# A change to a kernel

A Trainium2 kernel in raw Bass. Each change is traced through the code before it is run; then its result is given, and at the end why.

## The inputs

The reference program's inputs, by name, type and shape:

~~~text
x: float32 [1, 256, 512]
ctx_1024: float32 [1, 25088, 512]
L0_xattn_Wq: float32 [128, 512]
L0_xattn_bq: float32 [128]
L0_xattn_Wk: float32 [128, 512]
L0_xattn_bk: float32 [128]
L0_xattn_Wv: float32 [512, 512]
L0_xattn_bv: float32 [512]
L0_attn_W_kv_down: float32 [512, 128]
L0_attn_W_k_up: float32 [128, 512]
L0_attn_W_v_up: float32 [128, 512]
L0_attn_W_q: float32 [512, 512]
L0_attn_W_q_rope: float32 [512, 32]
L0_attn_W_k_rope: float32 [128, 32]
L0_attn_W_o: float32 [512, 512]
L0_ffn_gate_w: float32 [8, 512]
L0_ffn_wg: float32 [8, 512, 128]
L0_ffn_wu: float32 [8, 512, 128]
L0_ffn_wd: float32 [8, 128, 512]
~~~

## The kernel

This version passes the check below. Parts that the changes do not touch are left out, as marked.

~~~python
from contextlib import ExitStack
import concourse.bass as bass
from concourse import mybir
ALU = mybir.AluOpType
ACT = mybir.ActivationFunctionType
F32 = mybir.dt.float32
F32R = mybir.dt.float32r
BF16 = mybir.dt.bfloat16
U32 = mybir.dt.uint32
AX_X = mybir.AxisListType.X
P = 128
T = 256
D = 512
TILE = 2048
EPS = 1e-5
class Queues:
    def __init__(self, nc, ctx):
        self.nc, self.ctx = nc, ctx
        self.lists = {e: [] for e in ("sync", "scalar", "vector", "gpsimd", "tensor")}
        self.sems, self.count, self.seen = {}, {}, {}
    def put(self, eng, fn, waits=(), sig=None, inc=1):
        for m in waits:
            sem, value = m
            if self.seen.get((eng, sem), 0) < value:
                self.seen[(eng, sem)] = value
                self.lists[eng].append(("wait", self.sems[sem], value))
        if sig is None:
            self.lists[eng].append(("do", fn, None, 0))
            return None
        if sig not in self.sems:
            self.sems[sig] = self.ctx.enter_context(self.nc.semaphore("s_" + sig))
            self.count[sig] = 0
        self.count[sig] += inc
        self.lists[eng].append(("do", fn, self.sems[sig], inc))
        return sig, self.count[sig]
    def dma(self, eng, dst, src, sig, waits=()):
        return self.put(eng, lambda e: e.dma_start(dst, src), waits, sig, 16)
    def play(self, eng, e):
        for item in self.lists[eng]:
            if item[0] == "wait":
                e.wait_ge(item[1], item[2])
            else:
                ins = item[1](e)
                if item[2] is not None:
                    ins.then_inc(item[2], item[3])
def program(nc, x, ctxn, ctxt, wkt, wqt, wvt, bqk, bv, kvd, kup, vup, wq, qrope, krope, wo, gate, wg, wu, wd,
            cossin, ident, mask, iota, out):
    NB = ctxn.shape[0] // D
    SC = 1.0 / float(P) ** 0.5
    with ExitStack() as ctx:
        q = Queues(nc, ctx)
        put, dma = q.put, q.dma
        def sb(name, shape, dt=F32):
            return ctx.enter_context(nc.sbuf_tensor(name, shape, dt))
        def several(name, n, shape, dt=F32):
            with ExitStack() as group:
                return [group.enter_context(nc.sbuf_tensor(f"{name}{i}", shape, dt)) for i in range(n)]
        def once(name, shape, dt=F32):
            with nc.sbuf_tensor(name, shape, dt) as t:
                return t
        ps = [ctx.enter_context(nc.psum_tensor(f"ps{i}", [P, 1024], F32)) for i in range(4)]
        def bank(i):
            return ps[i // 2][:, 512 * (i % 2):512 * (i % 2) + 512]
        bqk_s = sb("bqk_s", [P, 2])
        id_s = sb("id_s", [P, P])
        x_s = sb("x_s", [P, 2, D])
        h_s = sb("h_s", [P, 2, D])
        yTh = once("yTh", [P, 4, T], F32R)
        hT = sb("hT", [P, 4, T])
# ... lines 70 to 85 left out
        kvd_s = sb("kvd_s", [P, 4, P])
# ... lines 87 to 105 left out
        def sm(name, shape, dt=F32):
            return stream.enter_context(nc.sbuf_tensor(name, shape, dt))
        rawt = sm("rawt", [P, TILE])
        rawn = sm("rawn", [P, TILE])
        th = sm("th", [P, TILE], F32R)
        tl = sm("tl", [P, TILE], F32R)
# ... lines 112 to 118 left out
        wkh = sm("wkh", [P, 512], F32R)
        wkl = sm("wkl", [P, 512], F32R)
# ... lines 121 to 127 left out
        wq_s = proj.enter_context(nc.sbuf_tensor("wq_s", [P, 4, D], F32))
# ... lines 129 to 140 left out
        def sa(name, shape, dt=F32):
            return att.enter_context(nc.sbuf_tensor(name, shape, dt))
        ckv = sa("ckv", [P, T])
        v_s = sa("v_s", [P, 2, D])
        qa = sa("qa", [P, 8, T])
        ka = sa("ka", [P, 8, T])
        rtx = ExitStack()
        rt = rtx.enter_context(nc.sbuf_tensor("rt", [32, 6, T], F32))
# ... lines 149 to 158 left out
        DX = [dma("sync", x_s[:, r, :], xr[:, r, :], f"dx{r}") for r in range(2)]
        DWK = dma("scalar", wk_s[:], wkt, "dwk")
        DID = dma("scalar", id_s[:], ident, "did")
        wq0 = zf
        DBK = dma("scalar", bqk_s[:], bqk, "dbk")
        ctn = ctxn.rearrange("(b p j) d -> b p (j d)", p=P, j=4)
        HALF = (slice(0, TILE // 2), slice(TILE // 2, TILE))
        n_rd, t_rd, n_ld, t_ld = {}, {}, {}, {}
        wst = h_s[:].rearrange("p a b -> p (a b)")
        def raw_t(b):
            return raw1 if b == 1 else rawt
        def load_t(b, k):
            old = [] if b < 2 else t_rd[0, k] if b == 2 else t_rd[b - 1, k]
            t_ld[b, k] = dma("sync", raw_t(b)[:, HALF[k]], ctxt[b][:, HALF[k]], f"dt{k}{'b' if b == 1 else ''}", old)
        KW = {}
        def raw_n(b, k):
            return wst if (b, k) == (1, 1) else rawn[:, HALF[k]]
        def load_n(b, k):
            old = [] if b == 0 else hm if (b, k) == (1, 1) else n_rd[0, 1] if (b, k) == (2, 1) else n_rd[b - 1, k]
            n_ld[b, k] = dma("sync", raw_n(b, k), ctn[b][:, HALF[k]], "dn1b" if (b, k) == (1, 1) else f"dn{k}", old)
        for k in range(2):
            load_t(0, k)
        DWQ = dma("sync", wq0[:, 0:512], wqt, "dwq")
        for k in range(2):
            load_t(1, k)
        for k in range(2):
            load_n(0, k)
        Th, Tl, Nh, Nl, KP, KPH, KPL, S, ZF, ZH, ZL, AV, ZA = ({} for _ in range(13))
        def split_t(b, k):
            n = HALF[k]
            free = [] if b == 0 else [KW[0], Tl[0, k]] if b == 1 else [KP[b - 1]]
            Th[b, k] = put("scalar", lambda e: e.activation(th[:, n], raw_t(b)[:, n], ACT.Copy), [t_ld[b, k], *free], "th")
            return lambda: split_tl(b, k)
        def split_tl(b, k):
            n = HALF[k]
            Tl[b, k] = put("vector", lambda e: e.tensor_tensor(tl[:, n], raw_t(b)[:, n], th[:, n], ALU.subtract),
                           [t_ld[b, k], Th[b, k]] + ([KP[0]] if b == 1 else []), "tl")
            t_rd[b, k] = [Th[b, k], Tl[b, k]]
            if b == 0:
                load_t(2, k)
            elif 2 <= b < NB - 1:
                load_t(b + 1, k)
        def split_n(b, k, later=False):
            n, s_ = HALF[k], b % 2
            av = [AV[b - 2]] if b >= 2 else [m for k_ in range(2) for m in t_rd[1, k_]] if b else []
            Nh[b, k] = put("scalar", lambda e: e.activation(nh[s_][:, n], raw_n(b, k), ACT.Copy), [n_ld[b, k]] + av, "nh")
            def low():
                Nl[b, k] = put("vector", lambda e: e.tensor_tensor(nl[s_][:, n], raw_n(b, k), nh[s_][:, n], ALU.subtract),
                               [n_ld[b, k], Nh[b, k]] + av, "nl")
                n_rd[b, k] = [Nh[b, k], Nl[b, k]]
                if (b, k) == (0, 1):
                    load_n(2, 1)
                elif b + 1 < NB and (b, k) != (1, 1):
                    load_n(b + 1, k)
            return low if later else low()
        WZ = put("gpsimd", lambda e: e.memset(wz[:], 0.0), (), "wz")
        for k in range(14):
            put("tensor", lambda e: e.matmul(bank(7), wz[:, 0:P], wz[:], start=True, stop=True), [WZ])
        Z0 = put("gpsimd", lambda e: e.memset(zacc[:], 0.0), (), "pz")
        ONE = put("gpsimd", lambda e: e.memset(one_s[:], 1.0), (), "pz")
        SQ0 = put("vector", lambda e: e.memset(sq[:], 1.0), (), "sq0")
        WARM = [put("scalar", lambda e: e.activation(sq[0:1, 1:2], sq[0:1, 0:1], ACT.Sqrt), [SQ0], "lnw")]
        WKH = put("scalar", lambda e: e.activation(wkh[:], wk_s[:], ACT.Copy), [DWK], "wkh")
        def stat(k, n=2):
            return st[:, k:k + n]
# ... lines 224 to 233 left out
        m = put("vector", lambda e: e.reciprocal(stat(26), stat(24)), [m], "ln")
        def first_keys(w, t, c, wait, opens=False, mark=None):
            n = slice(512 * c, 512 * c + 512)
            return put("tensor", lambda e: e.matmul(bank(0), w[:, c * P:(c + 1) * P], t[:, n], start=opens,
                                                    stop=mark == "kp"), wait, mark)
        def first_rows(r):
            h = put("vector", lambda e: e.tensor_scalar(h_s[:, r, :], x_s[:, r, :], mv[:, r, 0:1], stat(26 + r, 1),
                                                        ALU.subtract, ALU.mult), [m], "lnh")
            for k in range(4):
                f = put("tensor", lambda e, k=k: e.transpose(bank(6 + r)[:, k * P:(k + 1) * P],
                                                             h_s[:, r, k * P:(k + 1) * P], id_s[:]),
                        [h, DID], "lnt" if k == 3 else None)
            return f
        low_t = [split_t(0, k) for k in range(2)]
        hm = [first_rows(0)]
        for c in range(2):
            first_keys(wkh, th, c, [WKH, Th[0, 0]], opens=c == 0)
        hm.append(first_rows(1))
        WK = put("vector", lambda e: e.tensor_tensor(wkl[:], wk_s[:], wkh[:], ALU.subtract), [WKH], "wkl")
        for c in range(2):
            first_keys(wkl, th, c, [WK])
        load_n(1, 1)
        tp = [bank(6 + r).rearrange("p (c n) -> p c n", c=4) for r in range(2)]
        hm = [put("scalar", lambda e: e.activation(hT[:, :, 0:P], tp[0], ACT.Copy, scale=2.0), [hm[0]], "lne_a"),
              put("vector", lambda e: e.tensor_scalar(hT[:, :, P:T], tp[1], 2.0, None, ALU.mult), [hm[1]], "lne_v")]
        put("scalar", lambda e: e.activation(sq[0:1, 6:7], sq[0:1, 0:1], ACT.Sigmoid), [SQ0], "sgw")
        for low in low_t:
            low()
        for c in range(4):
            QP_PE = put("tensor", lambda e, c=c: e.matmul(bank(6)[:, 0:T], wq0[:, c * P:(c + 1) * P], hT[:, c, :],
                                                          start=(c == 0), stop=(c == 3)), hm + [DWQ], "qp" if c == 3 else None)
        for c in range(2, 4):
            first_keys(wkh, th, c, [Th[0, 1]])
        for c in range(2, 4):
            KW[0] = first_keys(wkl, th, c, [], mark="kw" if c == 3 else None)
        for c in range(4):
            KP[0] = first_keys(wkh, tl, c, [Tl[0, c // 2]], mark="kp" if c == 3 else None)
        def keys(b, steps=range(3)):
            passes = [(wkh, th), (wkl, th), (wkh, tl)]
            for i in steps:
                w, t = passes[i]
                for c in range(4):
                    tH, tL = Th[b, c // 2], Tl[b, c // 2]
                    wait = [WKH, tH] + [KPL[k] for k in (b - 2,) if k in KPL] if i == 0 else \
                        [WK] if i == 1 else [tL]
                    KP[b] = put("tensor", lambda e, w=w, t=t, c=c, i=i: e.matmul(
                        bank(b % 2), w[:, c * P:(c + 1) * P], t[:, c * 512:(c + 1) * 512],
                        start=(i == 0 and c == 0), stop=(i == 2 and c == 3)), wait, "kp" if (i, c) == (2, 3) else None)
        def key_parts(b):
            KPH[b] = put("scalar", lambda e: e.activation(kph[:], bank(b % 2), ACT.Identity, bias=bqk_s[:, 1:2]),
                         [KP[b], DBK] + ([S[b - 1]] if b else []), "kph")
            KPL[b] = put("vector", lambda e: e.scalar_tensor_tensor(
                out=kpl[:], in0=bank(b % 2), scalar=bqk_s[:, 1:2], in1=kph[:],
                op0=ALU.add, op1=ALU.subtract), [KPH[b]], "kpl")
        def scores(b):
            turns = [(j, i) for j in range(4) for i in range(3)] if b else [(j, i) for i in range(3) for j in range(4)]
            for j, i in turns:
                o = bank(2 + j // 2)[:, T * (j % 2):T * (j % 2) + T]
                js = slice(j * P, (j + 1) * P)
                k, w = [(kph, qph), (kph, qpl), (kpl, qph)][i]
                wait = [[KPH[b], QPH], [QP], [KPL[b]]][i] + [ZF[k] for k in (b - 1,) if k in ZF]
                m = put("tensor", lambda e, o=o, js=js, k=k, w=w, i=i, j=j: e.matmul(
                    o, k[:, js], w[:], start=(i == 0 and j % 2 == 0), stop=(i == 2 and j % 2 == 1)), wait,
                    "s" if (i == 2 and j % 2) else None)
                if (i, j % 2) == (2, 1):
                    S[b, j // 2] = m
            S[b] = m
        def weights(b):
            for g in range(2):
                gs = slice(512 * g, 512 * g + 512)
                m = put("scalar", lambda e, g=g, gs=gs: e.activation(zf[:, gs], bank(2 + g), ACT.Sigmoid, scale=SC),
                        [S[b, g]] + ([ZL[b - 1], ZA[b - 1]] if b else [QP_PE]), "zf")
            ZF[b] = m
            av = [AV[b - 2]] if b >= 2 else []
            ZH[b] = put("scalar", lambda e: e.activation(zh[b % 2][:], zf[:], ACT.Copy), [ZF[b]] + av, "zh")
            ZL[b] = put("vector", lambda e: e.tensor_tensor(zl[b % 2][:], zf[:], zh[b % 2][:], ALU.subtract), [ZH[b]] + av, "zl")
        def weight_sum(b):
            ZA[b] = put("vector", lambda e: e.tensor_tensor(zacc[:], zacc[:], zf[:], ALU.add),
                        [ZF[b], Z0] + ([ZA[b - 1]] if b else []), "za")
        def values(b, js=range(4), rs=(0, 1), sig="av"):
            n_h, n_l = nh[b % 2], nl[b % 2]
            two = [(j, r) for j in (0, 1) for r in rs]
            passes = [(zh[b % 2], n_h), (zl[b % 2], n_h), (zh[b % 2], n_l)]
            if b == 0:
                turns = [(j, r, i) for i in (0, 2, 1) for j, r in two] + [(j, r, i) for j in (2, 3) for r in rs for i in range(3)]
            elif len(rs) == 1 and js[0] == 0:
                turns = [(j, rs[0], i) for i in (0, 2, 1) for j in js[:2]] + [(j, rs[0], i) for j in js[2:] for i in range(3)]
            else:
                turns = []
                for j in js:
                    turns += [(j, r, i) for i in (0, 2, 1) for r in rs] if j == 0 else \
                        [(j, r, i) for r in rs for i in range(3)]
            for j, r, i in turns:
                z, n = passes[i]
                nH, nL = Nh[b, j // 2], Nl[b, j // 2]
                wait = {0: [ZH[b], nH], 1: [ZL[b]], 2: [nL]}[i]
                AV[b] = put("tensor", lambda e, z=z, n=n, i=i, j=j, r=r: e.matmul(
                    bank(4 + r), z[:, j * T + r * P:j * T + r * P + P], n[:, j * D:(j + 1) * D],
                    start=(b == 0 and i == 0 and j == 0), stop=(b == NB - 1 and i == 2 and j == 3)),
                    wait, sig if (j, r, i) == (3, rs[-1], 2) else None)
            return AV[b]
        low_t = [split_t(1, 0)]
        QPH = put("scalar", lambda e: e.activation(qph[:], bank(6)[:, 0:T], ACT.Identity, bias=bqk_s[:, 0:1]),
                  [QP_PE, DBK], "qph")
        QP = put("vector", lambda e: e.scalar_tensor_tensor(
            out=qpl[:], in0=bank(6)[:, 0:T], scalar=bqk_s[:, 0:1], in1=qph[:], op0=ALU.add, op1=ALU.subtract),
            [QPH], "qpl")
        key_parts(0)
        low_t.append(split_t(1, 1))
        for low in low_t:
            low()
        split_n(0, 0)
        late = [(kvd_s[:], kvd), (qr_s[:], qrope), (kr_s[:], krope), (kup_s[:], kup),
                (vup_s[:], vup), (gate_s[:], gate), (cs_s[:], cossin), (mk_s[:], mask), (io_s[:], iota), (bv_s[:], bv)]
        def flat(t):
            return t.rearrange("p a b -> p (a b)")
        ups = [tuple(flat(t[:, 2 * k:2 * k + 2]) for t in (wvt, wvh, wvl)) for k in range(2)]
        ups += [tuple(flat(t[:, c]) for t in m) for m in ((wg, wgh, wgl), (wu, wuh, wul)) for c in range(4)]
        UP, DUP = [], []
        def up_load(i):
            DUP.append(dma("sync", wst, ups[i][0], "dup", UP[-1:]))
        def up_split(i):
            _, hi, lo = ups[i]
            m = put("scalar", lambda e: e.activation(hi, wst, ACT.Copy), DUP[-1:], "uph")
            UP.append(put("vector", lambda e: e.tensor_tensor(lo, wst, hi, ALU.subtract), [m], "upl"))
        for b in range(NB):
            if b < NB - 1:
                scores(b)
                weights(b)
                keys(b + 1)
                if b == 0:
                    split_n(0, 1)
                weight_sum(b)
                key_parts(b + 1)
                for k in range(2):
                    if b + 2 < NB:
                        split_t(b + 2, k)()
                for k in range(2):
                    split_n(b + 1, k)
                if b >= 2 and late:
                    LATE = dma("sync", *late.pop(0), "dlate")
                elif b >= 16 and b % 2 and len(UP) < len(ups):
                    up_split(len(UP))
                if b >= 15 and b % 2 and len(DUP) < len(ups):
                    up_load(len(DUP))
                if b == NB - 3:
                    DWQ2 = dma("sync", wq_s[:], wq, "dwq2", t_rd[NB - 1, 0] + t_rd[NB - 1, 1] + [n_ld[NB - 1, 1]])
                if b == NB - 2:
                    DWO = dma("sync", wo_s[:], wo, "dwo", n_rd[NB - 1, 0] + n_rd[NB - 1, 1])
                    DWD = [dma("sync", wds[k][:], wd[:, 2 * k:2 * k + 2, :].rearrange("p a b -> p (a b)"), f"dwd{k}",
                               [KP[NB - 1]]) for k in range(2)]
            if b < NB - 2:
                values(b)
        last = NB - 1
        values(last - 1, rs=(0,))
        scores(last)
        weights(last)
        weight_sum(last)
        ZS = put("vector", lambda e: e.tensor_reduce(zsum[:], zacc[:].rearrange("p (j n) -> p n j", j=4), AX_X, ALU.add),
                 [ZA[last]], "zs")
        values(last - 1, (0, 1, 2), (1,))
        DONE = [values(last, rs=(0,), sig="av0")]
        values(last - 1, (3,), (1,))
        x1, y_s, yT = x_s, h_s, hT
        def half(r):
            return slice(r * P, r * P + P)
        def transposes(src, r, bk, wait, sig):
            for k in range(4):
                m = put("tensor", lambda e, k=k: e.transpose(bank(bk)[:, k * P:(k + 1) * P],
                                                             src[:, r, k * P:(k + 1) * P], id_s[:]),
                        wait, sig if k == 3 else None)
            return m
        def chunks(bk):
            return bank(bk).rearrange("p (c n) -> p c n", c=4)
        def table(fn):
            put("scalar", lambda e: e.activation(sq[0:1, 1:2], sq[0:1, 0:1], fn), [SQ0], None)
        def sum_out(r):
            return put("scalar", lambda e: e.activation(y_s[:, r, :], bank(4 + r), ACT.Copy), [DONE[r]], "ya")
        def sum_turned(r, bk, mark):
            hi = put("scalar", lambda e: e.activation(yTh[:, :, half(r)], chunks(bk), ACT.Copy), [mark], "yt_e")
            lo = put("vector", lambda e: e.tensor_tensor(yTl[:, :, half(r)], chunks(bk), yTh[:, :, half(r)], ALU.subtract),
                     [hi, ZS], "yt_l")
            return hi, lo
        def project_v(r, bk, wait):
            hi, lo = YT[r]
            for i, (t, w, mark) in enumerate(((yTh, wvh, hi), (yTh, wvl, hi), (yTl, wvh, lo))):
                for c in range(4):
                    m = put("tensor", lambda e, t=t, w=w, c=c, i=i: e.matmul(
                        bank(bk), t[:, c, half(r)], w[:, c, :], start=(i == 0 and c == 0), stop=(i == 2 and c == 3)),
                        [mark, UP[1], *wait], "xp" if (i, c) == (2, 3) else None)
            return m
        def split_o(k):
            n = slice(2 * k, 2 * k + 2)
            hi = put("scalar", lambda e: e.activation(flat(woh[:, n]), flat(wo_s[:, n]), ACT.Copy), [DWO], "woh")
            return lambda: put("vector", lambda e: e.tensor_tensor(flat(wol[:, n]), flat(wo_s[:, n]), flat(woh[:, n]),
                                                                   ALU.subtract), [hi], "wol")
        def col(r, k, n=1):
            return st[:, 32 * r + k:32 * r + k + n]
        def norm_stats(r, bk, wait):
            X = put("vector", lambda e: e.tensor_tensor(x1[:, r, :], bank(bk), x1[:, r, :], ALU.add), wait, "x1")
            m = put("vector", lambda e: e.bn_stats(col(r, 0, 6), x1[:, r, :]), [X], "ln")
            m = put("vector", lambda e: e.bn_aggr(col(r, 8, 2), col(r, 0, 6)), [m], "ln")
            m = put("vector", lambda e: e.tensor_scalar(col(r, 12), col(r, 9), EPS, None, ALU.add), [m], "ln")
            return X, put("scalar", lambda e: e.activation(col(r, 14), col(r, 12), ACT.Sqrt), [m], "lnq")
        def norm_rows(r, mark):
            m = put("vector", lambda e: e.reciprocal(col(r, 16), col(r, 14)), [mark], "ln")
            m = put("vector", lambda e: e.scalar_tensor_tensor(
                out=col(r, 18), in0=col(r, 12), scalar=col(r, 16), in1=col(r, 14), op0=ALU.mult, op1=ALU.add), [m], "ln")
            m = put("vector", lambda e: e.reciprocal(col(r, 20), col(r, 18)), [m], "ln")
            return put("vector", lambda e: e.tensor_scalar(h_s[:, r, :], x1[:, r, :], col(r, 8), col(r, 20),
                                                           ALU.subtract, ALU.mult), [m], "lnh")
        table(ACT.Sqrt)
        YA = sum_out(0)
        m = transposes(y_s, 0, 6, [YA], "yt")
        YT = [sum_turned(0, 6, m)]
        values(last, (0,), (1,))
        for r in range(2):
            m = put("tensor", lambda e, r=r: e.matmul(bank(0)[:, r:r + 1], zsum[:, half(r)], one_s[:],
                                                      start=True, stop=True), [ZS, ONE, KPL[last]], "zs1" if r else None)
        XM = [project_v(0, 2, [ZF[last]])]
        low_o = [split_o(k) for k in range(2)]
        ZR = put("vector", lambda e: e.tensor_copy(zcol[:], bank(0)[:, 0:2]), [m], "zr")
        for r in range(2):
            XB = put("vector", lambda e, r=r: e.scalar_tensor_tensor(
                out=x_s[:, r, :], in0=bv_s[:], scalar=zcol[:, r:r + 1], in1=x_s[:, r, :], op0=ALU.mult, op1=ALU.add),
                [ZR, LATE], "xb")
        low_o[0]()
        DONE.append(values(last, (1, 2, 3), (1,), sig="av1"))
        X1, RS = [None, None], [None, None]
        X1[0], RS[0] = norm_stats(0, 2, [XM[0], XB])
        YB = [put("scalar", lambda e, w=w: e.activation(y_s[:, 1, w], bank(5)[:, w], ACT.Copy), [DONE[1]], "ya")
              for w in (slice(0, T), slice(T, D))]
        HN = [norm_rows(0, RS[0])]
        for k in range(4):
            m = put("tensor", lambda e, k=k: e.transpose(bank(7)[:, k * P:(k + 1) * P], y_s[:, 1, k * P:(k + 1) * P],
                                                         id_s[:]), [YB[k // 2]], "yt" if k == 3 else None)
        n = transposes(h_s, 0, 0, [HN[0], ZR], "lnt")
        YT.append(sum_turned(1, 7, m))
        HT = [put("vector", lambda e: e.tensor_scalar(hT[:, :, half(0)], chunks(0), 2.0, None, ALU.mult), [n], "lne_v")]
        WOL = low_o[1]()
        XM.append(project_v(1, 3, []))
        def project(psum, weights_of, rows, wait, sig):
            for c in range(4):
                m = put("tensor", lambda e, c=c: e.matmul(psum, weights_of(c), hT[:, c, rows], start=(c == 0),
                                                          stop=(c == 3)), wait, sig if c == 3 else None)
            return m
        CKV, QR, KR, KT, VT = ({} for _ in range(5))
        def latents(r, b_c, b_q, b_k, b_v, wait):
            n = half(r)
            m = project(bank(b_c)[:, 0:P], lambda c: kvd_s[:, c, :], n, [HT[r], *wait], "ck")
            CKV[r] = put("scalar", lambda e: e.activation(ckv[:, n], bank(b_c)[:, 0:P], ACT.Copy), [m], "ckv")
            QR[r] = project(bank(b_q)[:, 0:P], lambda c: qr_s[:, c, :], n, [X1[r], YT[1][0]], "qr")
            KR[r] = put("tensor", lambda e: e.matmul(bank(b_c)[:, 0:P], kr_s[:], ckv[:, n], start=True, stop=True),
                        [CKV[r]], "kr")
            for t in range(4):
                KT[r] = put("tensor", lambda e, t=t: e.matmul(bank(b_k)[:, P * t:P * t + P], kup_s[:, P * t:P * t + P],
                                                              ckv[:, n], start=(t == 0), stop=(t == 3)), [X1[r]],
                            "k" if t == 3 else None)
            values_up(r, b_v, 0)
        def values_up(r, b_v, k):
            w = slice(T * k, T * k + T)
            VT[r] = put("tensor", lambda e: e.matmul(bank(b_v)[:, w], ckv[:, half(r)], vup_s[:, w], start=k == 0, stop=k == 1),
                        [], "v" if k else None)
        ROT, KA, QA, VE = {}, {}, {}, {}
        def turned(which, r, bk, mark):
            n, k = half(r), 3 * which
            put("vector", lambda e: e.tensor_tensor(rt[:, k, n], bank(bk)[0:32, 0:P], cs_s[0:32, n], ALU.mult), [mark], "rt")
            m = put("vector", lambda e: e.tensor_tensor(rt[:, k + 1, n], bank(bk)[32:64, 0:P], cs_s[32:64, n], ALU.mult),
                    [], "rt")
            return put("vector", lambda e: e.tensor_tensor(rt[:, k + 2, n], rt[:, k, n], rt[:, k + 1, n], ALU.add), [m], "rt")
        def spread(which, r, dst, mark):
            n, k = half(r), 3 * which
            for u in range(2):
                ROT[which, r] = put("vector", lambda e, u=u: e.tensor_copy(
                    dst[64 * u + 32:64 * u + 64, :, n], rt[:, k + 2:k + 3, n].to_broadcast([32, 8, P])), [mark], "ro")
        def k_copies(r, bk):
            src = bank(bk).rearrange("p (t n) -> p t n", t=4)
            for i in range(4):
                KA[r] = put("scalar", lambda e, i=i: e.activation(
                    ka[64 * (i % 2):64 * (i % 2) + 32, i // 2::2, half(r)], src[32 * i:32 * i + 32], ACT.Copy), [KT[r]], "ka")
        def q_copies(g, mark, src, slots):
            done = []
            for i in range(4):
                d, b = qa[64 * (i % 2):64 * (i % 2) + 32, slots(i), :], src[32 * i:32 * i + 32]
                if i % 2:
                    done.append(put("vector", lambda e, b=b, d=d: e.tensor_copy(d, b), [mark], "qav"))
                else:
                    done.append(put("scalar", lambda e, b=b, d=d: e.activation(d, b, ACT.Copy), [mark], "qaa"))
            QA[g] = done
        def query(t, o, wait):
            return project(o, lambda c: wq_s[:, c, P * t:P * t + P], slice(0, T), wait, "q")
        latents(0, 1, 2, 4, 6, [])
        X1[1], RS[1] = norm_stats(1, 3, [XM[1]])
        k_copies(0, 4)
        HN.append(norm_rows(1, RS[1]))
        m = transposes(h_s, 1, 0, [HN[1], HT[0]], "lnt")
        values_up(0, 6, 1)
        VE[0] = put("scalar", lambda e: e.activation(v_s[:, 0, :], bank(6), ACT.Copy), [VT[0]], "ve_a")
        HT.append(put("vector", lambda e: e.tensor_scalar(hT[:, :, half(1)], chunks(0), 2.0, None, ALU.mult), [m], "lne_v"))
        f = turned(0, 0, 2, QR[0])
        spread(0, 0, qa, f)
        latents(1, 5, 7, 3, 0, [YB[1]])
        values_up(1, 0, 1)
        table(ACT.Exp)
        KT0 = turned(1, 0, 1, KR[0])
        spread(1, 0, ka, KT0)
        k_copies(1, 3)
        query(0, bank(1)[:, 0:T], [KT0, HT[1], DWQ2])
        QT = query(1, bank(1)[:, T:2 * T], [])
        spread(0, 1, qa, turned(0, 1, 7, QR[1]))
        f = turned(1, 1, 5, KR[1])
        q_copies(0, QT, bank(1).rearrange("p (t n) -> p t n", t=2), lambda i: slice(i // 2, 4, 2))
        spread(1, 1, ka, f)
        QT = query(2, bank(2)[:, 0:T], [ROT[0, 0]])
        VE[1] = put("scalar", lambda e: e.activation(v_s[:, 1, :], bank(0), ACT.Copy), [VT[1]], "ve_a")
        units = [(0, list(range(8))), (1, list(range(4))), (0, list(range(8, 16)))] + \
            [(1, list(range(4 * k, 4 * k + 4))) for k in range(1, 4)]
        NU = len(units)
        SB, TB = ((4, 6), (5, 7)), (0, 3)
        SS, NM, EX, TR, WT, PV, AE, RR = ({} for _ in range(8))
        def sbank(p, u):
            return bank(SB[p % 2][u])
        def a_scores(p):
            qt, heads = units[p]
            n = P * (qt + 1)
            wait = [*QA[heads[-1] // 8], *ROT.values(), KA[0], KA[1], VE[0]] if p else \
                [*QA[0], ROT[0, 0], ROT[1, 0], KA[0], VE[0]]
            for i, h in enumerate(heads):
                u, k = h % 2, i // 2
                rows = slice(64 * u, 64 * u + 64)
                put("tensor", lambda e, h=h, u=u, k=k, rows=rows, i=i: e.matmul(
                    sbank(p, u)[:, n * k:n * k + n], qa[rows, h // 2, half(qt)], ka[rows, h // 2, 0:n],
                    start=(i < 2), stop=False), wait + ([EX[p - 2, u]] if p >= 2 else []))
            c = 512 // n
            for u in range(2):
                o = sbank(p, u).rearrange("p (c n) -> p c n", c=c)[:, :, n - P:n]
                SS[p, u] = put("tensor", lambda e, o=o: e.matmul(
                    o, mk_s[:, 1, :], mk_s[:, 0:1, :].to_broadcast([P, c, P]), start=False, stop=True), [], "ss")
        def a_max(p, u):
            qt, heads = units[p]
            c, k = 4 // (qt + 1), 2 * p + u
            v = sbank(p, u).rearrange("p (c n) -> p c n", c=c)
            m = put("vector", lambda e: e.tensor_reduce(sm_s[:, k, 0:c], v, AX_X, ALU.max), [SS[p, u]], "mx")
            NM[p, u] = put("vector", lambda e: e.tensor_scalar(sm_s[:, k, 4:4 + c], sm_s[:, k, 0:c], -0.125, None,
                                                               ALU.mult), [m], "mx")
        def a_exp(p, u):
            qt, heads = units[p]
            n, k, w = P * (qt + 1), 2 * p + u, w_s[2 * (p % 2) + u]
            for c in range(512 // n):
                h = heads[u + 2 * c]
                EX[p, u] = put("scalar", lambda e, c=c, h=h: e.activation(
                    w[:, n * c:n * c + n], sbank(p, u)[:, n * c:n * c + n], ACT.Exp,
                    bias=sm_s[:, k, 4 + c:5 + c], scale=0.125, accum_out=esum[:, qt, h:h + 1]),
                    [NM[p, u]] + ([TR[p - 2, u]] if p >= 2 else []), "ex")
        def a_trans(p, u):
            for c in range(4):
                TR[p, u] = put("tensor", lambda e, c=c: e.transpose(
                    bank(TB[u])[:, c * P:c * P + P], w_s[2 * (p % 2) + u][:, c * P:c * P + P], id_s[:]),
                    [EX[p, u]] + ([WT[p - 1, u]] if p else [VE[1], KA[1]]) + ([RR[0]] if p == 4 else []),
                    "tr" if c == 3 else None)
        def a_evac(p, u, eng):
            wait = [TR[p, u]] + ([PV[p - 2]] if p >= 2 else [])
            dst = wT[2 * (p % 2) + u]
            if eng == "scalar":
                WT[p, u] = put("scalar", lambda e: e.activation(dst[:], bank(TB[u]), ACT.Copy), wait, "wta")
            else:
                WT[p, u] = put("vector", lambda e: e.tensor_copy(dst[:], bank(TB[u])), wait, "wtv")
        def a_pv(p):
            qt, heads = units[p]
# ... lines 603 to 613 left out
        def a_sums(qt):
            m = put("vector", lambda e: e.reciprocal(einv[:, qt, :], esum[:, qt, :]),
                    [EX[p, u] for p in range(NU) if units[p][0] == qt for u in range(2)], "rc")
            return put("vector", lambda e: e.tensor_copy(
                eexp, einv[:, qt, :].rearrange("p (h o) -> p h o", o=1).to_broadcast([P, 16, 32])),
                [m] + ([RR[0]] if qt else []), "rc")
        def a_spread(qt, bk, wait):
            for t in range(4):
                f = put("tensor", lambda e, t=t: e.matmul(
                    bank(bk)[:, P * t:P * t + P], eexp[:, 4 * t:4 * t + 4, :].rearrange("p h o -> p (h o)"), id_s[:],
                    start=(t == 0), stop=(t == 3)), wait, "rr" if t == 3 else None)
            return f
        def a_spread_out(qt, bk, mark):
            RR[qt] = put("scalar", lambda e: e.activation(rr, bank(bk), ACT.Copy), [mark] + ([AE[0]] if qt else []), "rr_s")
        AH, AL = {}, {}
        def a_norm(qt):
            src = bank(1 + qt).rearrange("p (t n) -> p t n", t=4)
            r4 = rr[:].rearrange("p (t n) -> p t n", t=4)
            n = half(qt)
            done = [RR[qt]] + [PV[p] for p in range(NU) if units[p][0] == qt]
            AH[qt] = put("vector", lambda e: e.tensor_tensor(aTh[:, :, n], src, r4, ALU.mult), done, "ah")
            def rest():
                AE[qt] = put("vector", lambda e: e.tensor_tensor(aT[:, :, n], src, r4, ALU.mult), [], "ae")
                AL[qt] = put("vector", lambda e: e.tensor_tensor(aTl[:, :, n], aT[:, :, n], aTh[:, :, n], ALU.subtract),
                             [AE[qt]], "al")
            return rest
        def project_o(r, bk, wait):
            n = half(r)
            for i, (t, w, mark) in enumerate(((aTh, woh, AH[r]), (aTh, wol, AH[r]), (aTl, woh, AL[r]))):
                for c in range(4):
                    m = put("tensor", lambda e, t=t, w=w, c=c, i=i: e.matmul(
                        bank(bk), t[:, c, n], w[:, c, :], start=(i == 0 and c == 0), stop=(i == 2 and c == 3)),
                        [mark, WOL, *wait],
                        "wo" if (i, c) == (2, 3) else None)
            return m
        def turns(p):
            a_trans(p, 0)
            a_trans(p, 1)
        def maxima(p):
            a_max(p, 0)
            a_max(p, 1)
        def exps(p):
            a_exp(p, 0)
            a_exp(p, 1)
        a_scores(0)
        maxima(0)
        q_copies(1, QT, bank(2)[:, 0:T], lambda i: 4 + i // 2)
        QT = query(3, bank(1)[:, 0:T], QA[0])
        exps(0)
        q_copies(1, QT, bank(1)[:, 0:T], lambda i: 6 + i // 2)
        a_scores(1)
        maxima(1)
        turns(0)
        a_evac(0, 0, "scalar")
        a_evac(0, 1, "vector")
        exps(1)
        a_scores(2)
        maxima(2)
        a_pv(0)
        turns(1)
        a_evac(1, 0, "vector")
        a_evac(1, 1, "vector")
        exps(2)
        a_scores(3)
        maxima(3)
        turns(2)
        a_evac(2, 0, "scalar")
        a_evac(2, 1, "vector")
# ... lines 682 to 685 left out
        maxima(4)
        turns(3)
        a_evac(3, 0, "scalar")
        a_evac(3, 1, "vector")
# ... lines 690 to 702 left out
        XO = [project_o(0, 6, [EX[4, 1]])]
# ... lines 704 to 712 left out
        HN[0] = norm_rows(0, RS[0])
        a_pv(5)
        a_norm(1)()
        HP, LG, OH = {}, {}, {}
        def norm_turn(r, bk, wait):
            return transposes(h_s, r, bk, [HN[r], *wait], "lnt")
        def norm_parts(r, bk, m):
            n, t = half(r), chunks(bk)
            hi = put("scalar", lambda e: e.activation(hTh[:, :, n], t, ACT.Copy, scale=2.0), [m], "lne_h")
            lo = put("vector", lambda e: e.scalar_tensor_tensor(
                out=hTl[:, :, n], in0=t, scalar=2.0, in1=hTh[:, :, n], op0=ALU.mult, op1=ALU.subtract), [hi], "lne_l")
            full = put("scalar", lambda e: e.activation(hT[:, :, n], t, ACT.Copy, scale=2.0), [lo], "lne_a")
            HP[r] = [lo, full]
        def logits(r, bk, wait):
            for c in range(4):
                m = put("tensor", lambda e, c=c: e.matmul(bank(bk)[:, 0:8], hT[:, c, half(r)], gate_s[:, c, :],
                                                          start=(c == 0), stop=(c == 3)), [*HP[r], *wait],
                        "lg" if c == 3 else None)
            LG[r] = put("vector", lambda e: e.tensor_copy(lg[:, r, :], bank(bk)[:, 0:8]), [m], "gt")
            a = put("vector", lambda e: e.max(mx[:, r, :], lg[:, r, :]), [LG[r]], "gt")
            a = put("vector", lambda e: e.max_index(ix[:, r, :], mx[:, r, :], lg[:, r, :]), [a], "gt")
            a = put("vector", lambda e: e.tensor_copy(ixf[:, r:r + 1], ix[:, r, 0:1]), [a], "gt")
            OH[r] = put("vector", lambda e: e.tensor_scalar(oh[:, r, :], io_s[:], ixf[:, r:r + 1], None, ALU.is_equal),
                        [a], "gt")
        GU, GM, SQR, IT, TI, ITH, ITL, WD = ({} for _ in range(8))
        UB, IB = ((5, 7), (4, 0)), (3, 6)
        def experts_up(r, k, j, wait):
            wh, wl = ((wgh, wgl), (wuh, wul))[j]
            n = 0
            for c in range(4):
                for w, h in ((wh, hTh), (wl, hTh), (wh, hTl)):
                    n += 1
                    GU[r, k, j] = put("tensor", lambda e, w=w, h=h, c=c, n=n: e.matmul(
                        bank(UB[k][j]), h[:, c, half(r)], w[:, c, 4 * k:4 * k + 4, :].rearrange("p a b -> p (a b)"),
                        start=(n == 1), stop=(n == 12)), [HP[r][0], UP[-1], *wait], "gu" if n == 12 else None)
        def square(r, k):
            mask = oh[:, r, 4 * k:4 * k + 4].rearrange("p (e o) -> p e o", o=1).to_broadcast([P, 4, P])
            old = [IT[r - 1, k]] if r else []
            GM[r, k] = put("vector", lambda e: e.scalar_tensor_tensor(
                out=gm[k][:].rearrange("p (e n) -> p e n", e=4), in0=bank(UB[k][0]).rearrange("p (e n) -> p e n", e=4),
                scalar=0.0, in1=mask, op0=ALU.max, op1=ALU.mult), [GU[r, k, 0], OH[r]] + old, "gm")
            SQR[r, k] = put("scalar", lambda e: e.activation(g2[k][:], gm[k][:], ACT.Square), [GM[r, k]] + old, "g2")
        def inter(r, k):
            IT[r, k] = put("vector", lambda e: e.tensor_tensor(it[k][:], bank(UB[k][1]), g2[k][:], ALU.mult),
                           [SQR[r, k], GU[r, k, 1]] + ([TI[r - 1, k]] if r else []), "it")
        def turn(r, k, wait):
            for c in range(4):
                TI[r, k] = put("tensor", lambda e, c=c: e.transpose(bank(IB[k])[:, c * P:c * P + P],
                                                                    it[k][:, c * P:c * P + P], id_s[:]),
                               [IT[r, k], *wait] + ([ITL[r - 1, k]] if r else []), "ti" if c == 3 else None)
            old = [WD[r - 1, k]] if r else []
            ITH[r, k] = put("scalar", lambda e: e.activation(ith[k][:], bank(IB[k]), ACT.Copy), [TI[r, k]] + old, "ith")
            ITL[r, k] = put("vector", lambda e: e.tensor_tensor(itl[k][:], bank(IB[k]), ith[k][:], ALU.subtract),
                            [ITH[r, k]] + old, "itl")
        def down(r, k, wait, b=None, cols=slice(0, D), mark="wd"):
            o = bank(1 + r) if b is None else bank(b)[:, 0:T]
            for i in range(4):
                e_ = 4 * k + i
                n = half(i)
                for j, (t, w) in enumerate(((ith, wdh), (ith, wdl), (itl, wdh))):
                    m = put("tensor", lambda e, t=t, w=w, n=n, j=j, e_=e_: e.matmul(
                        o, t[k][:, n], w[:, e_, cols], start=(e_ == 0 and j == 0), stop=(e_ == 7 and j == 2)),
                        [ITH[r, k], ITL[r, k], WDP[e_ // 2], *wait], mark if (i, j) == (3, 2) else None)
            WD[r, k] = m
            return m
        WDP = []
        def down_part(k):
            n = slice(2 * k, 2 * k + 2)
            h_, l_ = (t[:, n].rearrange("p a b -> p (a b)") for t in (wdh, wdl))
            m = put("scalar", lambda e: e.activation(h_, wds[k % 2][:], ACT.Copy), [DWD[k], XO[1]], "wdh")
            WDP.append(put("vector", lambda e: e.tensor_tensor(l_, wds[k % 2][:], h_, ALU.subtract), [m], "wdl"))
            if k < 2:
                DWD.append(dma("sync", wds[k][:], wd[:, 2 * k + 4:2 * k + 6, :].rearrange("p a b -> p (a b)"),
                               f"dwd{k}", [WDP[k]]))
        outr = out.rearrange("a (r p) d -> p (a r) d", p=P)
        def store(r, mark, b, cols):
            m = put("vector", lambda e: e.tensor_tensor(o_s[:, r, cols], b, x1[:, r, cols], ALU.add), [mark], "o")
            return dma("sync", outr[:, r, cols], o_s[:, r, cols], "dout", [m])
# ... lines 791 to 796 left out
        HN[1] = norm_rows(1, RS[1])
# ... lines 798 to 827 left out
        for b, cols, wait in sides:
            down(1, 0, wait, b, cols)
        for b, cols, _ in sides:
            OUT = store(1, down(1, 1, [], b, cols), bank(b)[:, 0:T], cols)
# ... lines 832 to 834 left out
        def _(e):
            q.play("sync", e)
        @block.scalar
        def _(e):
            q.play("scalar", e)
        @block.vector
        def _(e):
            q.play("vector", e)
        @block.gpsimd
        def _(e):
            q.play("gpsimd", e)
        @block.tensor
        def _(e):
            q.play("tensor", e)
def kernel(**inputs):
# ... lines 850 to 855 left out
    def chunked(w):
        return c(w.reshape(4, P, -1).transpose(1, 0, 2))
# ... lines 858 to 860 left out
    def swapped(w):
        s = np.concatenate([w[:, 16:], w[:, :16]], 1)
        return np.concatenate([w, s, w, s], 1)
# ... lines 864 to 868 left out
    arrays = {
# ... lines 870 to 891 left out
        "iota": c(np.tile(np.arange(8, dtype=np.float32), (P, 1))),
# ... lines 893 to 895 left out
    for name, a in arrays.items():
        feed[f"in_{name}"] = a
        args.append(nc.dram_tensor(f"in_{name}", a.shape, mybir.dt.from_np(a.dtype), kind="ExternalInput").ap())
    args.append(nc.dram_tensor("out_0", (1, T, D), F32, kind="ExternalOutput").ap())
# ... lines 900 to 903 left out
~~~

## The check

Each version is built for the chip and then run in the instruction-level simulator with its race detector on. The run must end, and the outputs must be finite and agree with the reference within bounds. A version can fail by a data race, a semaphore race, a deadlock, NaN or inf, wrong values, a read of memory that it has not written, or a refusal by the build. The simulator fills memory that was never written with NaN and refuses most reads of bytes that still belong to an earlier tile.

## Change 1, to the kernel above

~~~diff
--- before.py
+++ after.py
@@ -179,10 +179,10 @@
         for k in range(2):
             load_t(0, k)
         DWQ = dma("sync", wq0[:, 0:512], wqt, "dwq")
+        load_n(0, 0)
         for k in range(2):
             load_t(1, k)
-        for k in range(2):
-            load_n(0, k)
+        load_n(0, 1)
         Th, Tl, Nh, Nl, KP, KPH, KPL, S, ZF, ZH, ZL, AV, ZA = ({} for _ in range(13))
         def split_t(b, k):
             n = HALF[k]
@@ -268,17 +268,16 @@
             KW[0] = first_keys(wkl, th, c, [], mark="kw" if c == 3 else None)
         for c in range(4):
             KP[0] = first_keys(wkh, tl, c, [Tl[0, c // 2]], mark="kp" if c == 3 else None)
-        def keys(b, steps=range(3)):
-            passes = [(wkh, th), (wkl, th), (wkh, tl)]
-            for i in steps:
-                w, t = passes[i]
-                for c in range(4):
-                    tH, tL = Th[b, c // 2], Tl[b, c // 2]
-                    wait = [WKH, tH] + [KPL[k] for k in (b - 2,) if k in KPL] if i == 0 else \
-                        [WK] if i == 1 else [tL]
-                    KP[b] = put("tensor", lambda e, w=w, t=t, c=c, i=i: e.matmul(
-                        bank(b % 2), w[:, c * P:(c + 1) * P], t[:, c * 512:(c + 1) * 512],
-                        start=(i == 0 and c == 0), stop=(i == 2 and c == 3)), wait, "kp" if (i, c) == (2, 3) else None)
+        EARLY = [(0, 0), (0, 1), (1, 0), (1, 1)]
+        LATER = [(0, 2), (0, 3), (1, 2), (1, 3), (2, 0), (2, 1), (2, 2), (2, 3)]
+        def keys(b, turns=None):
+            for i, c in turns or [(i, c) for i in range(3) for c in range(4)]:
+                w, t = [(wkh, th), (wkl, th), (wkh, tl)][i]
+                old = [KPL[b - 2]] if b >= 2 and i == 0 else []
+                wait = old + [WKH, WK, Tl[b, c // 2] if i == 2 else Th[b, c // 2]]
+                KP[b] = put("tensor", lambda e, w=w, t=t, c=c, i=i: e.matmul(
+                    bank(b % 2), w[:, c * P:(c + 1) * P], t[:, c * 512:(c + 1) * 512],
+                    start=(i == 0 and c == 0), stop=(i == 2 and c == 3)), wait, "kp" if (i, c) == (2, 3) else None)
         def key_parts(b):
             KPH[b] = put("scalar", lambda e: e.activation(kph[:], bank(b % 2), ACT.Identity, bias=bqk_s[:, 1:2]),
                          [KP[b], DBK] + ([S[b - 1]] if b else []), "kph")
@@ -332,17 +331,17 @@
                     start=(b == 0 and i == 0 and j == 0), stop=(b == NB - 1 and i == 2 and j == 3)),
                     wait, sig if (j, r, i) == (3, rs[-1], 2) else None)
             return AV[b]
-        low_t = [split_t(1, 0)]
+        low_n = split_n(0, 0, later=True)
         QPH = put("scalar", lambda e: e.activation(qph[:], bank(6)[:, 0:T], ACT.Identity, bias=bqk_s[:, 0:1]),
                   [QP_PE, DBK], "qph")
         QP = put("vector", lambda e: e.scalar_tensor_tensor(
             out=qpl[:], in0=bank(6)[:, 0:T], scalar=bqk_s[:, 0:1], in1=qph[:], op0=ALU.add, op1=ALU.subtract),
             [QPH], "qpl")
+        low_n()
+        split_t(1, 0)()
+        keys(1, EARLY)
         key_parts(0)
-        low_t.append(split_t(1, 1))
-        for low in low_t:
-            low()
-        split_n(0, 0)
+        split_t(1, 1)()
         late = [(kvd_s[:], kvd), (qr_s[:], qrope), (kr_s[:], krope), (kup_s[:], kup),
                 (vup_s[:], vup), (gate_s[:], gate), (cs_s[:], cossin), (mk_s[:], mask), (io_s[:], iota), (bv_s[:], bv)]
         def flat(t):
@@ -360,7 +359,7 @@
             if b < NB - 1:
                 scores(b)
                 weights(b)
-                keys(b + 1)
+                keys(b + 1, None if b else LATER)
                 if b == 0:
                     split_n(0, 1)
                 weight_sum(b)
@@ -469,7 +468,7 @@
                                                          id_s[:]), [YB[k // 2]], "yt" if k == 3 else None)
         n = transposes(h_s, 0, 0, [HN[0], ZR], "lnt")
         YT.append(sum_turned(1, 7, m))
-        HT = [put("vector", lambda e: e.tensor_scalar(hT[:, :, half(0)], chunks(0), 2.0, None, ALU.mult), [n], "lne_v")]
+        HT = [[put("vector", lambda e: e.tensor_scalar(hT[:, :, half(0)], chunks(0), 2.0, None, ALU.mult), [n], "lne_v")]]
         WOL = low_o[1]()
         XM.append(project_v(1, 3, []))
         def project(psum, weights_of, rows, wait, sig):
@@ -480,7 +479,7 @@
         CKV, QR, KR, KT, VT = ({} for _ in range(5))
         def latents(r, b_c, b_q, b_k, b_v, wait):
             n = half(r)
-            m = project(bank(b_c)[:, 0:P], lambda c: kvd_s[:, c, :], n, [HT[r], *wait], "ck")
+            m = project(bank(b_c)[:, 0:P], lambda c: kvd_s[:, c, :], n, [*HT[r], *wait], "ck")
             CKV[r] = put("scalar", lambda e: e.activation(ckv[:, n], bank(b_c)[:, 0:P], ACT.Copy), [m], "ckv")
             QR[r] = project(bank(b_q)[:, 0:P], lambda c: qr_s[:, c, :], n, [X1[r], YT[1][0]], "qr")
             KR[r] = put("tensor", lambda e: e.matmul(bank(b_c)[:, 0:P], kr_s[:], ckv[:, n], start=True, stop=True),
@@ -501,14 +500,17 @@
             m = put("vector", lambda e: e.tensor_tensor(rt[:, k + 1, n], bank(bk)[32:64, 0:P], cs_s[32:64, n], ALU.mult),
                     [], "rt")
             return put("vector", lambda e: e.tensor_tensor(rt[:, k + 2, n], rt[:, k, n], rt[:, k + 1, n], ALU.add), [m], "rt")
-        def spread(which, r, dst, mark):
+        def spread(which, r, dst, mark, u):
             n, k = half(r), 3 * which
-            for u in range(2):
-                ROT[which, r] = put("vector", lambda e, u=u: e.tensor_copy(
-                    dst[64 * u + 32:64 * u + 64, :, n], rt[:, k + 2:k + 3, n].to_broadcast([32, 8, P])), [mark], "ro")
-        def k_copies(r, bk):
+            d, a = dst[64 * u + 32:64 * u + 64, :, n], rt[:, k + 2:k + 3, n].to_broadcast([32, 8, P])
+            if u and r:
+                m = put("scalar", lambda e: e.activation(d, a, ACT.Copy), [mark], "roa")
+            else:
+                m = put("vector", lambda e: e.tensor_copy(d, a), [mark], "ro")
+            ROT.setdefault((which, r), []).append(m)
+        def k_copies(r, bk, part=range(4)):
             src = bank(bk).rearrange("p (t n) -> p t n", t=4)
-            for i in range(4):
+            for i in part:
                 KA[r] = put("scalar", lambda e, i=i: e.activation(
                     ka[64 * (i % 2):64 * (i % 2) + 32, i // 2::2, half(r)], src[32 * i:32 * i + 32], ACT.Copy), [KT[r]], "ka")
         def q_copies(g, mark, src, slots):
@@ -524,27 +526,37 @@
             return project(o, lambda c: wq_s[:, c, P * t:P * t + P], slice(0, T), wait, "q")
         latents(0, 1, 2, 4, 6, [])
         X1[1], RS[1] = norm_stats(1, 3, [XM[1]])
-        k_copies(0, 4)
+        k_copies(0, 4, range(2))
         HN.append(norm_rows(1, RS[1]))
-        m = transposes(h_s, 1, 0, [HN[1], HT[0]], "lnt")
+        m = [put("tensor", lambda e, k=k: e.transpose(bank(0 if k < 2 else 7)[:, k * P:(k + 1) * P],
+                                                      h_s[:, 1, k * P:(k + 1) * P], id_s[:]),
+                 [HN[1], *HT[0], *YT[1]], "lnt") for k in range(4)]
         values_up(0, 6, 1)
-        VE[0] = put("scalar", lambda e: e.activation(v_s[:, 0, :], bank(6), ACT.Copy), [VT[0]], "ve_a")
-        HT.append(put("vector", lambda e: e.tensor_scalar(hT[:, :, half(1)], chunks(0), 2.0, None, ALU.mult), [m], "lne_v"))
+        HT.append([put("vector", lambda e: e.tensor_scalar(hT[:, 0:2, half(1)], chunks(0)[:, 0:2], 2.0, None, ALU.mult),
+                       [m[1]], "lne_v"),
+                   put("scalar", lambda e: e.activation(hT[:, 2:4, half(1)], chunks(7)[:, 2:4], ACT.Copy, scale=2.0),
+                       [m[3]], "lne_a")])
+        k_copies(0, 4, range(2, 4))
         f = turned(0, 0, 2, QR[0])
-        spread(0, 0, qa, f)
+        spread(0, 0, qa, f, 0)
+        spread(0, 0, qa, f, 1)
         latents(1, 5, 7, 3, 0, [YB[1]])
         values_up(1, 0, 1)
+        VE[0] = put("scalar", lambda e: e.activation(v_s[:, 0, :], bank(6), ACT.Copy), [VT[0]], "ve_a")
         table(ACT.Exp)
-        KT0 = turned(1, 0, 1, KR[0])
-        spread(1, 0, ka, KT0)
+        f = KT0 = turned(1, 0, 1, KR[0])
+        spread(1, 0, ka, f, 0)
+        spread(1, 0, ka, f, 1)
         k_copies(1, 3)
-        query(0, bank(1)[:, 0:T], [KT0, HT[1], DWQ2])
+        query(0, bank(1)[:, 0:T], [KT0, *HT[1], DWQ2])
         QT = query(1, bank(1)[:, T:2 * T], [])
-        spread(0, 1, qa, turned(0, 1, 7, QR[1]))
+        f = turned(0, 1, 7, QR[1])
+        spread(0, 1, qa, f, 0)
+        spread(0, 1, qa, f, 1)
         f = turned(1, 1, 5, KR[1])
         q_copies(0, QT, bank(1).rearrange("p (t n) -> p t n", t=2), lambda i: slice(i // 2, 4, 2))
-        spread(1, 1, ka, f)
-        QT = query(2, bank(2)[:, 0:T], [ROT[0, 0]])
+        spread(1, 1, ka, f, 0)
+        QT = query(2, bank(2)[:, 0:T], ROT[0, 0])
         VE[1] = put("scalar", lambda e: e.activation(v_s[:, 1, :], bank(0), ACT.Copy), [VT[1]], "ve_a")
         units = [(0, list(range(8))), (1, list(range(4))), (0, list(range(8, 16)))] + \
             [(1, list(range(4 * k, 4 * k + 4))) for k in range(1, 4)]
@@ -556,8 +568,8 @@
         def a_scores(p):
             qt, heads = units[p]
             n = P * (qt + 1)
-            wait = [*QA[heads[-1] // 8], *ROT.values(), KA[0], KA[1], VE[0]] if p else \
-                [*QA[0], ROT[0, 0], ROT[1, 0], KA[0], VE[0]]
+            wait = [*QA[heads[-1] // 8], *(m for r in ROT.values() for m in r), KA[0], KA[1], VE[0]] if p else \
+                [*QA[0], *ROT[0, 0], *ROT[1, 0], KA[0], VE[0]]
             for i, h in enumerate(heads):
                 u, k = h % 2, i // 2
                 rows = slice(64 * u, 64 * u + 64)
@@ -658,6 +670,7 @@
         a_scores(0)
         maxima(0)
         q_copies(1, QT, bank(2)[:, 0:T], lambda i: 4 + i // 2)
+        spread(1, 1, ka, f, 1)
         QT = query(3, bank(1)[:, 0:T], QA[0])
         exps(0)
         q_copies(1, QT, bank(1)[:, 0:T], lambda i: 6 + i // 2)
~~~

### Trace

1. The hunks, in order.
- Loads: `load_n(0, 0)` moves ahead of `load_t(1, k)` on sync; `rawn`, `dn0`.
- `keys`: takes (i, c) turns, `EARLY` and `LATER`; bank `b % 2`, `kp`.
- Prologue reorder: `split_n(0, 0, later=True)`, `split_t(1, k)`, `keys(1, EARLY)`, `key_parts(0)`; `th`, `tl`, `nh`, `nl`, banks 0, 1.
- Loop: `keys(1, LATER)` at b = 0.
- `HT[r]` becomes a list, unpacked in `latents`.
- `spread` takes `u`; ScalarE copy with new semaphore `roa` when `u and r`; `k_copies` takes `part`.
- Row 1 transposes split over banks 0 and 7; `hT` copies split over VectorE and ScalarE; `VE[0]` moves later.
- `a_scores` waits flatten `ROT`; `spread(1, 1, ka, f, 1)` moves after `q_copies(1, ...)`.

2. Loads. Each of these DMAs has its own semaphore and an empty wait list. On `dn0`, the next load is `load_n(1, 0)`, issued in `low()` behind `n_rd[0, 0]`, whose instructions wait for `dn0` = 16. `load_n(1, 1)` uses `dn1b` and `wst`. Could two DMAs share `dt0b` or `dn1`? One is in flight at a time on each, so no count can be met two ways.

3. `keys` waits. `Tl[b, c // 2] if i == 2 else Th[b, c // 2]` evaluates one branch only; `EARLY` looks up `Th[1, 0]`, defined by `split_t(1, 0)()` one line above. `LATER` needs `Th[1, 1]`, `Tl[1, 0]`, `Tl[1, 1]`, all traced before the loop. `EARLY` plus `LATER` is 4 + 8 = 12 distinct turns; `start` falls on (0, 0), `stop` and `kp` on (2, 3). Counts: `KP[0]` = 1, `KP[1]` = 2, up to `KP[NB-1]` = NB. During `EARLY`, `KP[1]` is `None`; `key_parts(0)` and `split_t(1, 1)` read only `KP[0]`, and `key_parts(1)` comes after `LATER`. For b = 2, a middle b and `NB-1`, `old = [KPL[b - 2]]` is defined, since `key_parts(b - 2)` was traced earlier.

4. The open group in bank 1. Between `EARLY` and `LATER`, `scores(0)` starts groups in banks 2 and 3. The Trainium skill, "PSUM — Partial Sum Buffer", states that a start flag clears written-bits only in the bank holding the output, so the partial sum in bank 1 survives although banks share a 1024-column tensor. `key_parts(0)` reads bank 0 while `EARLY` writes bank 1: different banks. Bank 1 has no earlier user in the printed lines.

5. `th`, `tl` reuse. `Th[1, 0]` overwrites the first half of `th` behind `[KW[0], Tl[0, 0]]`; `KW[0]` sits on the last batch-0 matmul reading `th`, and "TensorE: Matmul & The Clock Gate" in the Trainium skill states that matmuls finish in program order. `EARLY` reads columns 0 to 1023; `Th[1, 1]` writes 1024 to 2047 meanwhile: disjoint. `Tl[1, k]` waits `KP[0]`; `Th[2, k]` waits `KP[1]`, which covers `EARLY`.

6. Prologue cycle? ScalarE: `Nh[0,0]`, `QPH`, `Th[1,0]`, `KPH[0]`, `Th[1,1]`. VectorE: `QP`, `Nl[0,0]`, `Tl[1,0]`, `KPL[0]`, `Tl[1,1]`. TensorE: `QP_PE`, `KW[0]`, `KP[0]`, `EARLY`, `scores(0)`. Every mark waited on is traced before its waiter, on all queues, so trace order is itself a feasible schedule. The definitions of `nh`, `nl`, `raw1` are left out. `Nh[0,0]` now precedes `QPH` and `KPH[0]`; it stays behind `WKH` and the `hT` copy on ScalarE, and the earlier placement of `load_n(0, 0)` changes no wait, as it had none. `Nh[1, k]` keeps `t_rd[1, k_]`, both filled before the loop.

7. Row 1 transposes. k = 0, 1 write bank 0 columns 0 to 255; k = 2, 3 write bank 7 columns 256 to 511. Earlier bank 0 reader: `HT[0]`, waited. Earlier bank 7 readers: `YT[1]` = (hi, lo), both waited. `lnt` now rises on each transpose: n+1 to n+4, only TensorE increments it; `m[1]` = n+2, `m[3]` = n+4. VectorE reads bank 0 after n+2 while TensorE may write bank 7: no shared bank. `chunks(0)[:, 0:2]` and `chunks(7)[:, 2:4]` are [128, 2, 128] over exactly those columns, matching `hT[:, 0:2, half(1)]` and `hT[:, 2:4, half(1)]`. ScalarE reading PSUM with `ACT.Copy, scale=2.0` into fp32 SBUF is legal.

8. Who last read `hT[:, 2:4, half(1)]`? The old writers precede these reads: `lne_v` comes before `QP_PE` by its wait on `hm`, and `yt_e` before the readers of `yTh` by their waits on its mark.

9. Later writers of banks 0 and 7. `latents(1, 5, 7, 3, 0, ...)`: the first `project` waits `*HT[1]`, so `QR[1]` (bank 7) and `values_up(1, 0, 0)` (bank 0), behind it on the TensorE queue, follow both readers. `KT[1]` writes bank 3 behind `X1[1]`, unchanged.

10. `k_copies(0, 4)` in two parts: `ka` counts 1, 2, then 3, 4; `KA[0]` = 4, `KA[1]` = 8. Bank 4 is next written by `a_scores(0)`, waiting `KA[0]`. `VE[0]` reads bank 6 after `VT[0]` from `values_up(0, 6, 1)`; `v` counts 1 then 2, and `VE[0]` holds mark 1 although traced after `values_up(1, 0, 1)`. Bank 6 is next written by `a_scores(0)`, waiting `VE[0]`. `a_pv` is partly left out; it follows `a_scores(0)` on TensorE.

11. `spread`. All eight (which, r, u) cases are traced. ScalarE takes (0, 1, 1) and (1, 1, 1): source `rt` partitions 0 to 31, broadcast step 0, destination partitions 96 to 127, 32 partitions, quadrant-aligned; the free shape is [8, 128] on both sides. `rt[:, 2, half(1)]` is written by the mark `f` and not rewritten, since each (k, n) slice has one writer. The late call still sees `f` = `turned(1, 1, 5, KR[1])`: nothing rebinds it before. `q_copies` and `k_copies` write partitions 0 to 31 and 64 to 95, disjoint from these.

12. Readers of the rotated rows. `a_scores(0)` has qt = 0, n = 128, reads `half(0)` only, and waits both marks of `ROT[0, 0]` and `ROT[1, 0]`. `a_scores(1)` onwards waits all eight, `roa` = 1, 2 included, the late one being traced before it. `query(2)` overwrites bank 2 behind `ROT[0, 0]`, which follows the final add of `turned(0, 0, 2, ...)` on the FIFO VectorE queue.

13. Is `rt` reused while the late copy reads it? `rtx = ExitStack()` suggests its bytes go to later tensors; those lines are left out. Printed first writers after that point: `exps(0)` (`w_s`, `esum`), `maxima(0)` (`sm_s`), `a_evac(0, ...)` (`wT`). `exps(0)` is behind the late copy on ScalarE, but its wait `NM[0, u]` does not pass through `roa` = 2. `a_evac` follows `a_scores(1)`, which does. In the old order too, `a_scores(0)` waited on neither row 1 spread, only VectorE order stood between.

14. Weighing. No printed line gives a certain fault. A possible one is a later tensor over `rt` written without a path from `roa` = 2; nothing printed shows that overlap. The riskiest new printed access is the ScalarE read of bank 7 ahead of the `QR[1]` write, closed by `[*HT[r], *wait]` in `latents`. The version should pass.

Verdict before the run: it passes the check (chance of passing: 72 in 100).

### Result

The version passed the check. It also gave the right result on a Trainium2 chip.

## Why change 1 passed

A near version failed with a data race:

~~~text
PsumBankConflict: PSUM bank conflict (core 0): Activation READ(ps0) and the earlier DVE READ(ps0) both use PSUM bank 0, partitions 0-31, and nothing orders them: the earlier instruction is DVE instruction #394 and engine Activation is only synchronized with DVE instructions through #393.
Prior Instruction I-2899 : DVE TensorScalarPtr wait:S[s_lnt]>=4 out=[dt.float32@hT_set+128:[[1024, 128], [256, 2], [1, 128]]] in=[dt.float32@ps0_set:[[1024, 128], [1, 256]], 2] op0=AluOpType.mult reverse0=False op1=AluOpType.bypass reverse1=False apply_transpose=False is_tensor_scalar_addr=False is_scalar_tensor_tensor=False is_tensor_tensor_scan=False negate_second_output=False  update:S[s_lne_v]++1
[cut]
~~~

From that version to this one:

~~~diff
--- before.py
+++ after.py
@@ -529,10 +529,12 @@
         k_copies(0, 4, range(2))
         HN.append(norm_rows(1, RS[1]))
-        m = transposes(h_s, 1, 0, [HN[1], *HT[0]], "lnt")
+        m = [put("tensor", lambda e, k=k: e.transpose(bank(0 if k < 2 else 7)[:, k * P:(k + 1) * P],
+                                                      h_s[:, 1, k * P:(k + 1) * P], id_s[:]),
+                 [HN[1], *HT[0], *YT[1]], "lnt") for k in range(4)]
         values_up(0, 6, 1)
         HT.append([put("vector", lambda e: e.tensor_scalar(hT[:, 0:2, half(1)], chunks(0)[:, 0:2], 2.0, None, ALU.mult),
-                       [m], "lne_v"),
-                   put("scalar", lambda e: e.activation(hT[:, 2:4, half(1)], chunks(0)[:, 2:4], ACT.Copy, scale=2.0),
-                       [m], "lne_a")])
+                       [m[1]], "lne_v"),
+                   put("scalar", lambda e: e.activation(hT[:, 2:4, half(1)], chunks(7)[:, 2:4], ACT.Copy, scale=2.0),
+                       [m[3]], "lne_a")])
         k_copies(0, 4, range(2, 4))
         f = turned(0, 0, 2, QR[0])
~~~

The most fragile place is the split copy of row 1 into `hT`. VectorE waits on `m[1]` and ScalarE on `m[3]`, and nothing orders the two. It holds because `bank(0 if k < 2 else 7)` sends chunks 2 and 3 to bank 7. ScalarE reads `chunks(7)[:, 2:4]` while VectorE reads `chunks(0)[:, 0:2]`.

The deciding rule comes from the Trainium skill, "PSUM — Partial Sum Buffer": two engines on one bank and quadrant at once collide, even when both read and their columns are disjoint. The message applies the same rule.

In the near version both copies waited on one mark and both read bank 0. I-2899 is the VectorE copy. It reads 256 columns of `ps0_set` and writes `hT_set+128`. It waits `s_lnt` >= 4: two counts from `first_rows`, one from row 0, one from row 1. The Activation instruction is cut from the message. Among the printed lines only the read of `chunks(0)[:, 2:4]` fits: the next ScalarE read of bank 0, `VE[1]`, follows `latents(1, ...)`, which waits `*HT[1]`. The kernel before the change had a single VectorE reader there.

Bank 7 needs its own guards. The marks of `YT[1]`, which TensorE already waits for in `project_v(1, 3, [])`, hold the transposes behind its earlier readers, and `[*HT[r], *wait]` holds `QR[1]` behind the ScalarE read. Dropping either guard was not run.

The trace in hindsight. The forecast was right. Steps 7 and 9 decided it: they placed the transposes in banks 0 and 7 and closed the earlier readers and later writers of both banks. Step 7 set VectorE only against TensorE. It did not set the two `hT` copies against each other, which is the pair that the near version broke. Step 14 ranked the ScalarE read of bank 7 ahead of the `QR[1]` write as the riskiest printed access. Step 6 rested on left-out definitions, step 10 on the partly left-out `a_pv`, and step 13 on a guess about reuse of `rt`. The race detector flagged no race from such reuse, which settles that doubt for the check.

To carry over. When one PSUM evacuation is split between VectorE and ScalarE, check that the two reads fall in different banks or quadrants, or that one waits on the other; disjoint columns of one bank are not enough. If part of the output moves to a second bank, check that bank's earlier readers and its next writer.
